# A change to a kernel

A Trainium2 kernel in raw Bass. Each change is traced through the code before it is run; then its result is given, and at the end why.

## The inputs

From the reference program:

~~~python
kernel_name = 'mk_prb_d1_jaxref_r8_0222c1'
~~~

The reference program's inputs, by name, type and shape:

~~~text
L0_attn_q_input: float32 [4, 512, 256]
L0_attn_Wq: float32 [256, 256]
L0_attn_bq: float32 [256]
L0_attn_Wk: float32 [16, 256]
L0_attn_bk: float32 [16]
L0_attn_Wv: float32 [16, 256]
L0_attn_bv: float32 [16]
L0_attn_Wo: float32 [256, 256]
L0_attn_bo: float32 [256]
L0_ffn_w_router: float32 [256, 32]
L0_ffn_corr_bias: float32 [32]
L0_ffn_gate_w: float32 [32, 256, 176]
L0_ffn_up_w: float32 [32, 256, 176]
L0_ffn_down_w: float32 [32, 176, 256]
L0_ffn_sh_gate_w: float32 [256, 352]
L0_ffn_sh_up_w: float32 [256, 352]
L0_ffn_sh_down_w: float32 [352, 256]
~~~

## The kernel

This version passes the check below. Parts that the changes do not touch are left out, as marked.

~~~python
from contextlib import ExitStack
import numpy as np
import concourse.bass as bass
from concourse import mybir
F32 = mybir.dt.float32
BF16 = mybir.dt.bfloat16
F16 = mybir.dt.float16
U32 = mybir.dt.uint32
I32 = mybir.dt.int32
ALU = mybir.AluOpType
ACT = mybir.ActivationFunctionType
AX = mybir.AxisListType.X
P = 128
B, T, D = 4, 512, 256
NTOK = B * T
NT = NTOK // P
IT = T // P
KC = D // P
NH, HD = 16, 16
E, M = 32, 176
MC = M // 2
G, GE = 8, 4
TOPK = 6
K0 = 64
VRK = K0 + HD
LAST = 2
NPB = 3
NOB = 5
WCOL = KC * 2 * M + 2 * D
GU = KC * 2 * M
SUB = 2
SR = P // SUB
NSLOT = ((NTOK * TOPK) // SR + E - 1 + SUB - 1) // SUB
FULL = NTOK + P
ROUNDS = NSLOT // 2
assert NSLOT % 2 == 0
TOKEN = D + E
ROW = TOKEN + 4
HUGE = 3e38
BIG = 1e30
EPS = 1e-5
SCALE = 0.25
ST_GROUP = 4
NG = NH // ST_GROUP
NPX = 4
NXN = 8
NXG = 8
NY = 6
AHEAD = 4
NST = 4
S_BANKS, O_BANK, X_BANK = (4, 5), 6, 7
HEADS_SUM = 8
QP, KP = (0, 0, 1, 1, 0, 2), (0, 1, 0, 1, 2, 0)
X_CUTS = ((0, 2), (2, 4), (4, 8), (8, 12), (12, 16))
SH = ((0, P), (P, P), (2 * P, 2 * M - 2 * P))
DIES = ((18, 21), (21, 25), (25, 27), (27, 30), (30, 31), (31, 32))
NPAD = 4
EARLY_ROUTING, EARLY_CLEARS = 10, 18
CLEARED = (NSLOT + NPAD - 1) // NPAD
COPIED = 4
ZEROED = NTOK // (NPAD * P)
INITS = COPIED + SUB * 2 + 2 * (SUB - 1) * ZEROED + IT
NIX = 8
NCP = 2
PIECES = 8
TAIL_ORDER = (0, 1, 3, 2)
ROUND = float(1 << 23)
class Once:
    def __init__(self, eng):
        self.eng, self.top = eng, {}
    def wait_ge(self, sem, value):
        if value > self.top.get(id(sem), 0):
            self.top[id(sem)] = value
            self.eng.wait_ge(sem, value)
class Chain:
    def __init__(self, sem):
        self.sem, self.n = sem, 0
    def mark(self, ins):
        ins.then_inc(self.sem, 1)
        self.n += 1
        return self.n
class Plan:
    def __init__(self):
        self.steps, self.nth, self.kinds = [], {}, {}
        self.used, self.last_of = {}, [None] * 8
        self.count = [0] * 9
        self.before = {}
    def add(self, kind, *args):
        self.kinds[kind] = self.kinds.get(kind, 0) + 1
        self.nth[(kind, *args)] = self.kinds[kind]
        self.steps.append((kind, *args))
    def bank(self, key, *banks, speaker=None):
        self.before[key] = [u for u in dict.fromkeys(self.last_of[k] for k in banks) if u]
        speaker = banks[0] if speaker is None else speaker
        self.count[speaker] += 1
        self.used[key] = (speaker, self.count[speaker])
        for k in banks:
            self.last_of[k] = self.used[key]
def merged(a, b):
    out, j = [], 0
    for i, f in enumerate(a):
        out.append(f)
        upto = len(b) * (i + 1) // len(a)
        out += b[j:upto]
        j = upto
    return out
def proj_steps(*units):
    out = []
    for i in range(len(units) + 2):
        out += [(f"proj{n + 1}", *units[i - n]) for n in range(3) if 0 <= i - n < len(units)]
    return out
def max_steps(b):
    if b == 0:
        return [("maxu", b, i, h0, nh, 2) for i, nh in enumerate((4, 2, 1, 1)) for h0 in range(0, NH, nh * 2)]
    return [("maxu", b, i, h0, nh, 1) for g in range(NG) for i, nh in enumerate((4, 2, 1, 1))
            for h0 in range(g * ST_GROUP, (g + 1) * ST_GROUP, nh)]
def gate_steps(b):
    out = []
    for c in range(len(SH)):
        out += [("gate", b, c), *([("gated", b, c - 1)] if c else []), ("up", b, c)]
    return out + [("gated", b, len(SH) - 1)]
def send_steps(t0, t1):
    out = []
    for t in range(t0, t1):
        out += [("fetch", u) for u in (range(4) if t == 0 else [t + 3]) if u < NT]
        out += [("send", t, k) for k in range(TOPK)]
    return out
def load_steps(e0, e1):
    return [("load", e) for e in range(e0, e1)]
def attend_steps(streams):
    out, late, due = [], None, []
    for b in range(B):
        place, done = 0, [0] * len(streams[b])
        def filler():
            nonlocal place
            place += 1
            for n, (p0, p1, steps) in enumerate(streams[b]):
                upto = max(0, min(len(steps), -(-len(steps) * (place - p0) // (p1 - p0))))
                out.extend(steps[done[n]:upto])
                done[n] = max(done[n], upto)
        for g in range(NG):
            for j in range(IT):
                for half in range(2 if T - j * P > 256 else 1):
                    out.append(("S", b, g, j, half))
                    if half == 0:
                        filler()
                filler()
                out.extend(due[0] if due else [])
                due = due[1:]
                if late is not None:
                    out.append(("PV", *late))
                    if late[2] == IT - 1:
                        due = [[("heads", *late[:2])], []]
                        if late[1] == NG - 1:
                            due += [[("attT", late[0], 0)], [("attT", late[0], 1)]]
                filler()
                late = (b, g, j)
            if b + 2 < B:
                out.append(("stack", b + 2, g))
        assert done == [len(s) for _, _, s in streams[b]], (b, done)
    return out + [("PV", *late)]
def slots_of(j):
    return range(2 * j, 2 * j + 2) if 0 <= j < ROUNDS else ()
def make_plan():
    steps = [("stats", 0), ("stats", 1), ("norm", 0), ("rows_act", 0), ("stats", 2), ("norm", 1), ("rows_act", 1),
             ("stats", 3)]
    first = [(0, KC), (0, 0), (0, 1)]
    steps += [("proj1", *u) for u in first] + [("norm", 2), ("norm", 3), ("rows", 2), ("rows", 3), ("stats", 4), ("stats", 5)]
    steps += [("proj2", *u) for u in first] + [("gate", 0, 0), ("up", 0, 0), ("norm", 4), ("rows", 4), ("stats", 6)]
    steps += [("proj3", *u) for u in first] + [("stack", 0, 0), ("gate", 0, 1), ("up", 0, 1), ("norm", 5), ("rows", 5)]
    steps += [("stats", 7), ("norm", 6), ("rows", 6), ("norm", 7), ("rows", 7), ("gated", 0, 0), ("gated", 0, 1), ("masks",)]
    steps += [("gate", 0, 2), ("up", 0, 2), ("values", 0), ("gated", 0, 2)]
    steps += proj_steps((1, KC), (1, 0), (1, 1)) + [("values", 1), ("stack", 1, 0)]
    clears = [("clear", n) for n in range(CLEARED)]
    routing = [*[("groups", n) for n in range(3)], ("group_max",), *[("gtop", n) for n in range(4)], ("rmask",),
               *[("mtop", n) for n in range(4)], ("combine",), ("totals",), ("ranks",), ("offsets",), ("slot_experts",),
               *[("places", n) for n in range(6)]]
    steps += gate_steps(1)[:7]
    early = proj_steps((2, KC), (3, KC)) + [("values", 2), ("values", 3), ("sigmoid",)]
    later = gate_steps(1)[7:] + proj_steps((2, 0), (2, 1)) + gate_steps(2) + proj_steps((3, 0), (3, 1))
    others = early + merged(later, routing[:EARLY_ROUTING])
    steps += merged(merged(max_steps(0), others), clears[:EARLY_CLEARS])
    last = gate_steps(3)
    steps += [("clamp", 0)] + last[:4] + [("mrows", 0)] + last[4:6] + [("max_out", 0)] + last[6:] + [("warm",)]
    sends = send_steps(0, NT)
    third = len(sends) * 2 // 5
    streams = [
        [(0, 36, max_steps(1) + [("clamp", 1), ("mrows", 1)]), (38, 39, [("max_out", 1)]), (1, 42, routing[EARLY_ROUTING:]),
         (2, 36, merged(merged(clears[EARLY_CLEARS:], [("copy", n) for n in range(COPIED)]),
                        [("zero", n) for n in range(2 * ZEROED)]))],
        [(0, 36, max_steps(2) + [("clamp", 2), ("mrows", 2)]), (38, 39, [("max_out", 2)]), (14, 46, [("down", 0, i) for i in range(IT)]),
         (3, 48, sends[:third]), (8, 48, load_steps(0, DIES[0][0]))],
        [(0, 36, max_steps(3) + [("clamp", 3), ("mrows", 3)]), (38, 39, [("max_out", 3)]), (14, 40, [("down", 1, i) for i in range(IT)]),
         (0, 48, sends[third:2 * third]), (43, 44, load_steps(*DIES[0]))],
        [(14, 26, [("down", 2, i) for i in range(IT)]), (0, 28, sends[2 * third:]), (1, 2, load_steps(*DIES[1])),
         (14, 15, load_steps(*DIES[2])), (27, 28, load_steps(*DIES[3])), (35, 36, load_steps(*DIES[4])),
         (16, 17, [("spread",)]), (20, 21, [("experts",)]), (38, 39, [("first_rows",)]), (46, 47, load_steps(*DIES[5]))],
    ]
    steps += attend_steps(streams)
    steps += [("sa", 0), ("sa", 1), ("heads", B - 1, NG - 1), ("sa", 2), ("sa", 3), ("sb", 0), ("sb", 1),
              ("attT", B - 1, 0), ("attT", B - 1, 1)]
    plan = Plan()
    scores = maxes = singles = firsts = 0
    for kind, *a in steps:
        plan.add(kind, *a)
        if kind == "norm":
            for t in (2 * a[0], 2 * a[0] + 1):
                plan.bank(("norm", t), t % (4 if t < 8 else 2))
        elif kind in ("proj1", "values", "gate", "up"):
            plan.bank(("proj" if kind == "proj1" else kind, *a), 4 + firsts % 4)
            firsts += 1
        elif kind == "maxu" and a[0] == 0:
            plan.bank(("maxu", *a), 2 * (maxes % 2), 2 * (maxes % 2) + 1)
            maxes += 1
        elif kind in ("sa", "sb"):
            plan.bank((kind, *a), 2 * (kind == "sb") + a[0] % 2)
        elif kind in ("maxu", "down", "attT", "totals", "ranks", "experts"):
            plan.bank((kind, *a), S_BANKS[singles % 2])
            singles += 1
        elif kind in ("mrows", "heads"):
            plan.bank((kind, *a), X_BANK)
        elif kind == "S":
            plan.bank(("S", *a), 2 * (scores % 2), 2 * (scores % 2) + 1)
            scores += 1
        elif kind == "PV" and a[2] == 0:
            plan.bank(("O", a[0], a[1]), O_BANK, speaker=HEADS_SUM)
    for j in range(1, ROUNDS + 1):
        for i in slots_of(j + 1):
            plan.bank(("sa", i), i % 2)
        for i in slots_of(j - 1):
            plan.bank(("sc", i), 4 + i % 2)
        for i in slots_of(j):
            plan.bank(("sb", i), 2 + i % 2)
        for i in slots_of(j - 1):
            plan.bank(("sd", i), 6 + i % 2)
    for n in range(IT // 2):
        plan.bank(("tail", n), n)
    return plan
def build(nc, x, first, proj, tables, shared, sdn, wts, out):
    plan = make_plan()
    nth, used, before = plan.nth, plan.used, plan.before
    with ExitStack() as ctx:
        def sb(name, shape, dt=F32):
            return ctx.enter_context(nc.sbuf_tensor(name, shape, dt))
        def sbv(name, shape, dt=F32):
            return sb(name, shape, dt)[tuple(slice(None) for _ in shape)]
        def sem(name):
            return ctx.enter_context(nc.semaphore(name))
        def sems(name, n):
            return [sem(f"{name}{i}") for i in range(n)]
        weights = sb("weights", [P, E * WCOL])
        top = [E * WCOL - 37288]
        def carve(shape, dt=F32, parts=P):
            n = int(np.prod(shape))
            words = (n * mybir.dt.size(dt) + 31) // 32 * 8
            v = weights[0:parts, top[0]:top[0] + words]
            top[0] += words
            if dt != F32:
                v = v.bitcast(dt)
            v = v[:, 0:n]
            names = "abcd"[:len(shape)]
            if len(shape) > 1:
                v = v.rearrange(f"p ({' '.join(names)}) -> p {' '.join(names)}", **dict(zip(names, shape)))
            return v
        def parted(whole, shapes):
            at, views = 0, []
            for shape in shapes:
                n = int(np.prod(shape))
                v = whole[:, at:at + n]
                views.append(v.rearrange("p (a b) -> p a b", b=shape[-1]) if len(shape) > 1 else v)
                at += n
            assert at == whole.shape[1]
            return views
        xnT = sb("xnT", [P, KC, NTOK])
        attT = sb("attT", [P, KC, NTOK])
        first_sb = sb("first_sb", [P, P + 8 + SUB + 1 + E])
        id_sb, col_sb, sub_sb, part_sb, iota_sb = parted(first_sb, ((P,), (8,), (SUB,), (1,), (E,)))
        ecol = sbv("ecol", [P, SUB])
        shared_sb = sb("shared_sb", [P, D + KC * D + KC * 4 * M])
        bo_sb, wo_sb, sgu_sb = parted(shared_sb, ((D,), (KC, D), (KC, 4 * M)))
        last_hidden = sbv("last_hidden", [P, len(SH), T])
        first_k = sbv("first_k", [P, T], BF16)
        mask_sb = sbv("mask_sb", [P, 5, P], BF16)
        sdn_sb = sb("sdn_sb", [P, len(SH), D])
        posu = sbv("posu", [P, NT, 8], U32)
        stage = sbv("stage", [P, NST, ROW])
        v_sb = sbv("v_sb", [P, NT, 2 * HD])
        mx = sbv("mx", [P, 2, NH, IT])
        mrow = sbv("mrow", [P, 3, P])
        slot_rows = mrow.rearrange("p a b -> p (a b)")
        spread = slot_rows[:, 0:P]
        erow = slot_rows[0:1, 0:SUB * P].bitcast(I32).rearrange("p (q s) -> p q s", q=SUB)
        eid = slot_rows[:, SUB * P:SUB * P + NSLOT]
        mpart = sbv("mpart", [P, 2, 3, P], BF16)
        lrec = sbv("lrec", [P, 2, IT, ST_GROUP])
        q32 = carve([NPB, T])
        parts_sb = carve([NPB, 3, T], BF16)
        vr_sb = carve([2, T])
        stats = carve([NT, 6])
        mv = carve([NT, 2])
        rstd = carve([NT])
        half_neg = carve([NT])
        sh_act = carve([2, T])
        pexp_first = [carve([2, T]) for _ in range(NPX)]
        proj_sb = carve([KC * D + KC * VRK + KC + 1 + HD + E])
        wq_sb, wvrk_sb, bq_sb, bk_sb, bv_sb, cb_sb = parted(
            proj_sb, ((KC, D), (KC, VRK), (KC,), (1,), (HD,), (E,)))
        tables_sb = carve([E * NT + E * E + 5 * P])
        jc_sb, ltri_sb, masks32 = parted(tables_sb, ((E, NT), (E, E), (5, P)))
        pad_flat = carve([NPAD * ROW])
        pad_sb = pad_flat.rearrange("p (i c) -> p i c", i=NPAD)
        pad_token = pad_flat.bitcast(U32).rearrange("p (i c) -> p i c", i=NPAD)[:, :, TOKEN]
        scores = carve([NT, E])
        sfc = carve([NT, E + 2])
        pairs = carve([6, NT, G])
        gsum = carve([NT, G + 4])
        top8 = carve([NT, 8])
        gsel = carve([NT, G + 4])
        masked = carve([NT, E + 2])
        picked = carve([NT, E + 2])
        sel = carve([NT, E])
        selb = carve([NT, E], BF16)
        comb_flat = carve([NT * (ROW - D)])
        comb = comb_flat.rearrange("p (t e) -> p t e", t=NT)
        comb_token = comb_flat.bitcast(U32).rearrange("p (t e) -> p t e", t=NT)[:, :, E]
        cnt = carve([E])
        cmp_a = carve([E, E])
        ntile = carve([E])
        ends = carve([E])
        offs = carve([E])
        pos = carve([NT, E])
        pos8 = carve([NT, 8])
        ecmp = carve([SUB, E])
        ntile_raw = carve([2, E])
        assert top[0] >= DIES[0][0] * WCOL
        dies = []
        def until(start, *key):
            dies.append((start, top[0], key))
        start = top[0]
        xin = carve([NT, D])
        xin_flat = xin.rearrange("p t d -> p (t d)")
        hidden = [xin_flat[:, n:n + len(SH) * T].rearrange("p (c t) -> p c t", t=T) for n in (0, NT * D // 2)]
        until(start, "down", 1, IT - 1)
        start = top[0]
        qs = [carve([NH, T], BF16)]
        until(start, "S", 2, NG - 1, IT - 1, 0)
        start = top[0]
        ks = [first_k, carve([T], BF16), carve([T], BF16)]
        xn = carve([NXN, D])
        until(start, "attT", 2, 1)
        start = top[0]
        hidden += [carve([len(SH), T]), last_hidden]
        until(start, "down", 2, IT - 1)
        start = top[0]
        qs.append(carve([NH, T], BF16))
        for g in range(NG):
            dies.append((start + g * ST_GROUP * T // 2, start + (g + 1) * ST_GROUP * T // 2, ("S", 3, g, IT - 1, 0)))
        assert top[0] == E * WCOL
        early_rows = attT[:, 0, 0:2 * T].rearrange("p (a b) -> p a b", a=2)
        o_sb = [xn[:, 0:4, :].rearrange("p (a b) d -> p a (b d)", a=2)] * (B - 1) + [early_rows]
        att = [xn[:, 4:8, :]] * (B - 1) + [attT[:, 1, 0:2 * T].rearrange("p (a b) -> p a b", a=IT)]
        sgu_flat = sgu_sb.rearrange("p a b -> p (a b)")
        ores = [sgu_flat[:, i * D:(i + 1) * D] for i in range(NOB)]
        pexp_later = [xnT[:, :, i * T:(i + 1) * T] for i in range(NPX)]
        slot_at = [0]
        xflat = xnT[:, :, :].rearrange("p a b -> p (a b)")
        def slot_view(n):
            v = xflat[:, slot_at[0]:slot_at[0] + n]
            slot_at[0] += n
            return v
        xg = [stage[:, i, :] for i in range(NST)] + [slot_view(ROW) for _ in range(NXG - NST)]
        xgT = [slot_view(D).rearrange("p (a b) -> p a b", a=KC) for _ in range(4)]
        sg = [slot_view(M) for _ in range(2)]
        hh = [slot_view(M) for _ in range(2)]
        hT = [slot_view(2 * P).rearrange("p (a b) -> p a b", a=2) for _ in range(2)]
        index = slot_view(NIX).bitcast(U32)
        weight = slot_view(NIX * (E + 1)).rearrange("p (a b) -> p a b", a=NIX)
        assert slot_at[0] <= KC * NTOK
        rows_of_two = [(c, D * i) for c in range(KC) for i in range(IT)]
        ys = [attT[:, c, at:at + D] for c, at in rows_of_two[:NY]]
        second_gu = [attT[:, :, 2 * T:2 * T + 2 * M], sgu_flat[:, 0:GU].rearrange("p (a b) -> p a b", a=KC)]
        second_dn = [sgu_flat[0:MC, GU:GU + 2 * D], attT[0:MC, 1, 2 * D:4 * D]]
        bank = ctx.enter_context(nc.psum_tensor("bank", [P, 8, 512], F32))
        rows_d = nc.dram_tensor("rows_d", [NTOK, ROW], F32).ap()
        q_d = nc.dram_tensor("q_d", [B, 3, D, T], BF16).ap()
        k_d = nc.dram_tensor("k_d", [B, 3, HD, T], BF16).ap()
        xg_d = nc.dram_tensor("xg_d", [CLEARED * NPAD * P, ROW], F32).ap()
        acc_d = [nc.dram_tensor(f"acc_d{i}", [SUB * FULL, D], F32).ap() for i in range(2)]
        x_v = x.rearrange("(t p) d -> p t d", p=P)
        filled, emptied = sems("filled", 8), sems("emptied", 9)
        x_in = sems("x_in", len(X_CUTS))
        first_in, proj_in, tables_in, shared_in, sdn_in = [
            sem(n) for n in ("first_in", "proj_in", "tables_in", "shared_in", "sdn_in")]
# ... lines 394 to 414 left out
        pad_ready, sigmoid_done, silu_done = [sem(n) for n in ("pad_ready", "sigmoid_done", "silu_done")]
        proj_units = [s[1:] for s in plan.steps if s[0] == "proj1"]
        score_units = [s[1:] for s in plan.steps if s[0] == "S"]
        sub_by = {u: "dve" if u[0] == 0 or u[1] == KC else "pool" for u in proj_units}
        sub_nth = {u: sum(sub_by[v] == sub_by[u] for v in proj_units[:i + 1]) for i, u in enumerate(proj_units)}
# ... lines 420 to 423 left out
        def heads_of(j, half):
            if T - j * P > 256:
                return (2 * half, 2 * half + 1), 1
            return (0, 1, 2, 3), 2
        def pexp_of(b, u):
            return (pexp_first if b == 0 else pexp_later)[u % NPX]
        def acc_of(i):
            return i % 2 if i < NSLOT - LAST else 0
        def slot_before(i):
            return next((j for j in range(i - 1, -1, -1) if acc_of(j) == acc_of(i)), None)
        def piece(h):
            return slice(h * NT * D // PIECES, (h + 1) * NT * D // PIECES)
        def part_of(a, q):
            n = SUB * a + q
            return weights[:, n * NT * D:(n + 1) * NT * D]
        def tokens_of(rows, h, n=1):
            b, t = TAIL_ORDER[h // 2], h % 2 * IT // 2
            return rows[b * T:(b + 1) * T, :].rearrange("(p t) d -> p (t d)", t=IT)[:, t * D:(t + n * IT // 2) * D]
        def load_parts(eng, w, q):
            for a in (1, 0):
                last = max(i for i in range(NSLOT) if acc_of(i) == a)
                w.wait_ge(added[last % NY], 16 * (last // NY + 1))
                k, n = used["sd", NSLOT - 1]
                w.wait_ge(filled[k], n)
                for h in range(0, PIECES, a + 1):
                    eng.dma_start(part_of(a, q)[:, h * D * 2:(h + a + 1) * D * 2],
                                  tokens_of(acc_d[a][q * FULL:(q + 1) * FULL], h, a + 1)).then_inc(part_in[a * PIECES + h], 16)
        def sync_program(eng):
# ... lines 452 to 454 left out
            def rows(g):
                w.wait_ge(norm_done, 2 * g + 2)
                s = 2 * g % NXN
                eng.dma_start(rows_d[2 * g * P:(2 * g + 2) * P, 0:D].rearrange("(t p) d -> p t d", p=P),
                              xn[:, s:s + 2, :]).then_inc(row_out[g % 4], 16)
            def split_out(b, c):
                u = (b, c)
                i = qk_nth[u] % NPB
                r, n = (0, P) if c < KC else (K0, HD)
                w.wait_ge(low_done[sub_by[u]], sub_nth[u])
                dst = q_d[b, :, c * P:(c + 1) * P, :] if c < KC else k_d[b]
                eng.dma_start(dst.rearrange("a p t -> p a t"), parts_sb[r:r + n, i]).then_inc(qk_out[i], 16)
# ... lines 467 to 481 left out
            def clear(n):
                w.wait_ge(pad_ready, 1)
                eng.dma_start(xg_d[n * NPAD * P:(n + 1) * NPAD * P, :].rearrange("(p i) c -> p i c", i=NPAD),
                              pad_sb).then_inc(cleared, 16)
            def fetch(t):
                if t == 0:
                    w.wait_ge(comb_out, 16)
                    for i in range(4):
                        w.wait_ge(row_out[i], 32)
                w.wait_ge(sent[t % NST], 16 * TOPK * (t // NST))
                eng.dma_start(stage[:, t % NST, :], rows_d[t * P:(t + 1) * P, :]).then_inc(fetched[t % NST], 16)
# ... lines 493 to 510 left out
            def store(b, i):
                k, n = used["down", b, i]
                t = b * IT + i
                w.wait_ge(emptied[k], n)
                eng.dma_start(acc_d[0][t * P:(t + 1) * P, :], ores[t % NOB]).then_inc(stored[t % NOB], 16)
            def load_rows(i):
                if i < NST:
                    for n in range(NST):
                        w.wait_ge(sent[n], 16 * TOPK * NT // NST)
                elif i < NXG:
                    w.wait_ge(pv_done, B * NG * IT)
                if i >= NXG:
                    k, n = used["sa", i - NXG]
                    w.wait_ge(filled[k], n)
                    w.wait_ge(weight_done, i - NXG + 1)
                eng.dma_start(xg[i % NXG], xg_d[i * P:(i + 1) * P, :]).then_inc(gathered[i % NXG], 16)
            for kind, *a in plan.steps:
                if kind == "rows":
                    rows(*a)
# ... lines 530 to 555 left out
                elif kind == "load":
                    load(*a)
                elif kind == "down":
                    store(*a)
                elif kind == "first_rows":
# ... lines 561 to 569 left out
        def scalar_program(eng):
            w, own = Once(eng), Chain(act_step)
            def load_const(dst, src, done):
                eng.dma_start(dst, src).then_inc(done, 16)
            load_const(first_sb[:, :], first, first_in)
            load_const(proj_sb, proj, proj_in)
            def turned_tokens(g):
                for t in (2 * g, 2 * g + 1):
                    k, n = used["norm", t]
                    w.wait_ge(filled[k], n)
                    eng.copy(xnT[:, :, t * P:(t + 1) * P],
                             bank[:, k, 0:D].rearrange("p (a b) -> p a b", a=KC)).then_inc(emptied[k], 1)
            def rows(g):
                w.wait_ge(norm_done, 2 * g + 2)
                s = 2 * g % NXN
                eng.dma_start(rows_d[2 * g * P:(2 * g + 2) * P, 0:D].rearrange("(t p) d -> p t d", p=P),
                              xn[:, s:s + 2, :]).then_inc(row_out[g % 4], 16)
# ... lines 587 to 609 left out
            def split_mid(b, c):
                i = qk_nth[b, c] % NPB
                r, m = (0, P) if c < KC else (K0, HD)
                w.wait_ge(rest_done[sub_by[b, c]], sub_nth[b, c])
                eng.copy(parts_sb[r:r + m, i, 1, :], q32[r:r + m, i, :]).then_inc(mid_done, 1)
            def logits(b):
                k, n = used["values", b]
                vr = bank[:, k, 0:IT * (HD + E)].rearrange("p (t c) -> p t c", t=IT)
                w.wait_ge(filled[k], n)
                w.wait_ge(values_done, b + 1)
                eng.copy(scores[:, b * IT:(b + 1) * IT, :], vr[:, :, HD:HD + E]).then_inc(emptied[k], 1)
            def sigmoids():
                k, n = used["values", B - 1]
                w.wait_ge(emptied[k], n)
                flat = scores.rearrange("p t e -> p (t e)")
                eng.activation(flat, flat, ACT.Sigmoid).then_inc(sigmoid_done, 1)
            def exps(b, g, j, half):
                k, n = used["S", b, g, j, half]
                u = px_of[b, g, j, half]
                wide = (T - j * P) * heads_of(j, half)[1]
                if b == 0:
                    for i in range(4):
                        w.wait_ge(row_out[i], 32)
                if u >= NPX:
                    w.wait_ge(pv_done, nth[("PV", *score_units[u - NPX][:3])])
                w.wait_ge(filled[k], n)
                eng.activation(pexp_of(b, u)[:, :, 0:wide], bank[:, k:k + 2, 0:wide], ACT.Exp).then_inc(emptied[k], 1)
            def head_rows(b, g):
                at = b * NG + g
                if at >= 2:
                    k2, n2 = used["heads", (at - 2) // NG, (at - 2) % NG]
                    w.wait_ge(filled[k2], n2)
                w.wait_ge(pv_done, nth["PV", b, g, IT - 1])
                eng.copy(o_sb[b][:, g % 2, :], bank[:, O_BANK, :]).then_inc(emptied[HEADS_SUM], 1)
            def turned_heads(b, half):
                k, n = used["attT", b, half]
                w.wait_ge(filled[k], n)
                eng.copy(attT[:, :, b * T + half * 2 * P:b * T + (half + 1) * 2 * P].rearrange("p c (i t) -> p i c t", t=P),
                         bank[:, k, :].rearrange("p (i c t) -> p i c t", i=2, c=KC)).then_inc(emptied[k], 1)
            def max_rows(b):
                w.wait_ge(mpart_done, b + 1)
                for j in range(3):
                    eng.dma_start(qs[b % 2][96 + j:97 + j, :, :].rearrange("p h (i t) -> p (h i) t", t=P),
                                  mpart[0:NH * IT, b % 2, j, :]).then_inc(max_in[b % 2], 16)
            def gate(b, c):
                k, n = used["gate", b, c]
                u = len(SH) * b + c
                m = SH[c][1]
                if u >= 2:
                    k3, n3 = used["up", (u - 2) // len(SH), (u - 2) % len(SH)]
                    w.wait_ge(emptied[k3], n3)
                w.wait_ge(filled[k], n)
                eng.activation(sh_act[0:m, u % 2, :], bank[0:m, k, :], ACT.Silu).then_inc(emptied[k], 1)
            def slot_turned(i):
                k, n = used["sa", i]
                if i >= 4:
                    k2, n2 = used["sb", i - 4]
                    w.wait_ge(filled[k2], n2)
                w.wait_ge(filled[k], n)
                eng.copy(xgT[i % 4], bank[:, k, 0:D].rearrange("p (a b) -> p a b", a=KC)).then_inc(emptied[k], 1)
            def slot_silu(i):
                k, n = used["sb", i]
                if i >= 2:
                    k2, n2 = used["sb", i - 2]
                    w.wait_ge(emptied[k2], n2)
                w.wait_ge(filled[k], n)
                eng.activation(sg[i % 2], bank[:, k, 0:M], ACT.Silu).then_inc(silu_done, 1)
            def slot_turned_hidden(i):
                k, n = used["sc", i]
                if i >= 2:
                    k2, n2 = used["sd", i - 2]
                    w.wait_ge(filled[k2], n2)
                w.wait_ge(filled[k], n)
                eng.copy(hT[i % 2][0:MC], bank[0:MC, k, 0:2 * P].rearrange("p (a b) -> p a b", a=2)).then_inc(emptied[k], 1)
            def slot_scaled(i):
                k, n = used["sd", i]
                w.wait_ge(added[i % NY], 16 * (i // NY))
                w.wait_ge(weight_done, i + 1)
                w.wait_ge(filled[k], n)
                eng.activation(ys[i % NY], bank[:, k, 0:D], ACT.Copy, scale=weight[:, i % NIX, E:]).then_inc(emptied[k], 1)
            for kind, *a in plan.steps:
                if kind == "norm":
                    turned_tokens(*a)
# ... lines 693 to 708 left out
                elif kind == "sigmoid":
                    sigmoids()
                elif kind == "warm":
                    eng.activation(lrec[:, 0, 0, 0:1], col_sb[:, 0:1], ACT.Exp, scale=-1.0)
                elif kind == "S":
# ... lines 714 to 718 left out
                elif kind == "gate":
                    gate(*a)
                elif kind == "max_out":
                    max_rows(*a)
                elif kind == "sa":
# ... lines 724 to 736 left out
        def vector_program(eng):
# ... lines 738 to 741 left out
            def constants_ready():
                w.wait_ge(first_in, 16)
                w.wait_ge(dve_step, 1)
                eng.tensor_copy(pad_token, col_sb[:, 4:8]).then_inc(pad_ready, 1)
            def token_numbers():
                w.wait_ge(tables_in, 16)
                w.wait_ge(pool_ready, 6)
                eng.tensor_scalar(comb_token, jc_sb[:, 0, :], col_sb[:, 0:1], None, ALU.add).then_inc(tokens_ready, 1)
            def statistics(g):
                piece = next(n for n, (t0, t1) in enumerate(X_CUTS) if t0 <= 2 * g < t1)
                w.wait_ge(x_in[piece], 16)
                for t in (2 * g, 2 * g + 1):
                    own.mark(eng.bn_stats(stats[:, t, :], xin[:, t, :]))
                for t in (2 * g, 2 * g + 1):
                    w.wait_ge(dve_step, own.n - 1 + t % 2)
                    ins = eng.bn_aggr(mv[:, t, :], stats[:, t, :])
                ins.then_inc(stats_done, 1)
            def normalize(g):
                for t in (2 * g, 2 * g + 1):
                    if t >= NXN:
                        k, n = used["norm", t - NXN]
                        w.wait_ge(filled[k], n)
                        w.wait_ge(row_out[g % 4], 16)
                    w.wait_ge(stats_done, g + 1)
                    w.wait_ge(rstd_done, g + 1)
                    eng.tensor_scalar(xn[:, t % NXN, :], xin[:, t, :], mv[:, t, 0:1], rstd[:, t:t + 1],
                                      ALU.subtract, ALU.mult).then_inc(norm_done, 1)
            def split_rest(b, c):
                i, u = qk_nth[b, c] % NPB, qk_nth[b, c]
                r, m = (0, P) if c < KC else (K0, HD)
                q3 = q32[r:r + m, i, :]
                w.wait_ge(high_done, u + 1)
                eng.tensor_tensor(q3, q3, parts_sb[r:r + m, i, 0, :], ALU.subtract).then_inc(rest_done["dve"], 1)
            def split_low(b, c):
                i, u = qk_nth[b, c] % NPB, qk_nth[b, c]
                r, m = (0, P) if c < KC else (K0, HD)
                w.wait_ge(mid_done, u + 1)
                eng.tensor_tensor(parts_sb[r:r + m, i, 2, :], q32[r:r + m, i, :], parts_sb[r:r + m, i, 1, :],
                                  ALU.subtract).then_inc(low_done["dve"], 1)
            def values(b):
                k, n = used["values", b]
                vr = bank[:, k, 0:IT * (HD + E)].rearrange("p (t c) -> p t c", t=IT)
                w.wait_ge(pool_ready, 2)
                w.wait_ge(filled[k], n)
                eng.tensor_tensor(v_sb[:, b * IT:(b + 1) * IT, 0:HD], vr[:, :, 0:HD],
                                  bv_sb.unsqueeze(1).to_broadcast([P, IT, HD]), ALU.add).then_inc(values_done, 1)
            def maximum(b, i, h0, nh, pair):
                k, n = used["maxu", b, i, h0, nh, pair]
                if b >= 2:
                    k2, n2 = used["mrows", b - 2]
                    w.wait_ge(filled[k2], n2)
                w.wait_ge(filled[k], n)
                wide = nh * (i + 1) * P
                eng.tensor_reduce(
                    mx[:, b % 2, h0:h0 + nh * pair, i].rearrange("p (k h) -> p k h", k=pair),
                    bank[:, k:k + pair, 0:wide].rearrange("p k (h s) -> p k h s", h=nh), AX, ALU.max).then_inc(emptied[k], 1)
            def clamp(b):
                k, n = used[max_steps(b)[-1]]
                w.wait_ge(emptied[k], n)
                eng.tensor_scalar(mx[:, b % 2], mx[:, b % 2], -BIG / 10, -1.0, ALU.max, ALU.mult).then_inc(clamp_done, 1)
            def max_parts(b):
                k, n = used["mrows", b]
                i, rows = b % 2, NH * IT
                w.wait_ge(filled[k], n)
# ... lines 806 to 832 left out
            def top(src, dst, done, quarter):
                ts = range(IT * quarter, IT * quarter + IT)
                for t in ts:
                    own.mark(eng.max(top8[:, t, :], src[:, t, :]))
                w.wait_ge(dve_step, own.n)
                for t in ts:
                    ins = eng.match_replace(dst[:, t, :], top8[:, t, :], src[:, t, :], HUGE)
                ins.then_inc(done, 1)
            def counts():
                k, n = used["totals",]
                w.wait_ge(filled[k], n)
                eng.tensor_reduce(cnt, bank[:, k, :].rearrange("p (t e) -> p e t", e=E), AX, ALU.add).then_inc(emptied[k], 1)
            def ranks():
                k, n = used["ranks",]
                w.wait_ge(filled[k], n)
                eng.tensor_copy(pos, bank[:, k, :].rearrange("p (t e) -> p t e", e=E)).then_inc(emptied[k], 1)
                k, n = used["totals",]
                w.wait_ge(emptied[k], n)
                own.mark(eng.tensor_scalar(ntile_raw[:, 0], cnt, (SR - 1) / 2, 1.0 / SR, ALU.add, ALU.mult))
                w.wait_ge(dve_step, own.n)
                own.mark(eng.tensor_scalar(ntile_raw[:, 1], ntile_raw[:, 0], ROUND, None, ALU.add))
                w.wait_ge(dve_step, own.n)
                eng.tensor_scalar(ntile, ntile_raw[:, 1], -ROUND, None, ALU.add).then_inc(ntile_done, 1)
            def slot_experts():
                w.wait_ge(ends_ready, 1)
                w.wait_ge(first_in, 16)
                for q in range(SUB):
                    ins = eng.tensor_scalar(ecmp[:, q], ends, sub_sb[:, q:q + 1], None, ALU.is_le)
                own.mark(ins)
                w.wait_ge(dve_step, own.n)
                own.mark(eng.tensor_reduce(ecol[:, 0:SUB], ecmp, AX, ALU.add))
                w.wait_ge(dve_step, own.n)
                eng.tensor_scalar(ecol[:, 0:SUB], ecol[:, 0:SUB], float(E - 1), None, ALU.min).then_inc(slot_experts_done, 1)
            def spread_experts():
                w.wait_ge(slot_experts_done, 1)
                eng.tensor_copy(spread.rearrange("p (q r) -> p q r", q=SUB),
                                ecol[:, 0:SUB].unsqueeze(2).to_broadcast([P, SUB, SR])).then_inc(spread_ready, 1)
            def expert_numbers():
                k, n = used["experts",]
                w.wait_ge(filled[k], n)
                eng.tensor_copy(erow, bank[0:1, k, 0:SUB * P].rearrange("p (q s) -> p q s", q=SUB))
                eng.tensor_copy(eid, bank[:, k, SUB * P:SUB * P + NSLOT]).then_inc(emptied[k], 1)
            def places(n):
                k6 = slice(0, TOPK)
                if 1 <= n < 5:
                    w.wait_ge(places_ready, 1)
                    for t in range(IT * (n - 1), IT * n):
                        ins = eng.max(pos8[:, t, :], pos[:, t, :])
                    own.mark(ins)
                elif n == 5:
                    w.wait_ge(dve_step, own.n)
                    eng.tensor_scalar(posu[:, :, k6], pos8[:, :, k6], -1.0, None, ALU.add).then_inc(places_done, 1)
            def gated(b, c):
                (k, n), (k2, n2) = used["gate", b, c], used["up", b, c]
                m, u = SH[c][1], len(SH) * b + c
                w.wait_ge(emptied[k], n)
                w.wait_ge(filled[k2], n2)
                eng.tensor_tensor(hidden[b][0:m, c, :], sh_act[0:m, u % 2, :], bank[0:m, k2, :],
                                  ALU.mult).then_inc(emptied[k2], 1)
            def with_bias(b, i):
                k, n = used["down", b, i]
                t = b * IT + i
                w.wait_ge(stored[t % NOB], 16 * (t // NOB))
                w.wait_ge(shared_in, 16)
                w.wait_ge(filled[k], n)
                eng.tensor_tensor(ores[t % NOB], bank[:, k, 0:D], bo_sb, ALU.add).then_inc(emptied[k], 1)
            def slot_gated(i):
                k, n = used["sb", i]
                if i >= 2:
                    k2, n2 = used["sc", i - 2]
                    w.wait_ge(filled[k2], n2)
                w.wait_ge(silu_done, i + 1)
                eng.tensor_tensor(hh[i % 2], sg[i % 2], bank[:, k, M:2 * M], ALU.mult).then_inc(emptied[k], 1)
            def slot_weight(i):
                w.wait_ge(gathered[i % NXG], 16 * (i // NXG + 1))
                if i >= NIX:
                    w.wait_ge(added[(i - NIX) % NY], 16 * ((i - NIX) // NY + 1))
                eng.tensor_scalar(index[:, i % NIX:i % NIX + 1], xg[i % NXG][:, TOKEN:TOKEN + 1].bitcast(U32),
                                  part_sb, None, ALU.add)
                own.mark(eng.scalar_tensor_tensor(weight[:, i % NIX, 0:E], iota_sb, eid[:, i:i + 1],
                                                  xg[i % NXG][:, D:TOKEN], ALU.is_equal, ALU.mult))
                w.wait_ge(dve_step, own.n)
                eng.tensor_reduce(weight[:, i % NIX, E:], weight[:, i % NIX, 0:E], AX, ALU.add).then_inc(weight_done, 1)
            second = {}
            def second_gate_up(i):
                if i == 0:
                    k2, n2 = used["experts",]
                    w.wait_ge(emptied[k2], n2)
                    k2, n2 = used["down", B - 2, IT - 1]
                    w.wait_ge(filled[k2], n2)
                    for t in range((B - 1) * IT):
# ... lines 924 to 931 left out
            def second_down(i):
                if i == 1:
                    k, n = used["attT", B - 1, 1]
                    w.wait_ge(filled[k], n)
                if i >= NCP:
                    k, n = used["sd", i - NCP]
                    w.wait_ge(filled[k], n)
                eng.tensor_copy(second_dn[i % NCP], weights[0:MC, bass.ds(second[i] * WCOL + GU, 2 * D)]
                                ).then_inc(second_dn_done, 1)
            for kind, *a in plan.steps:
                if kind == "stats":
                    statistics(*a)
# ... lines 944 to 951 left out
                elif kind == "maxu":
                    maximum(*a)
                elif kind == "clamp":
                    clamp(*a)
                elif kind == "mrows":
                    max_parts(*a)
                elif kind == "heads":
# ... lines 959 to 986 left out
                elif kind == "gated":
                    gated(*a)
                elif kind == "down":
                    with_bias(*a)
                elif kind == "sa" and a[0] < 2:
# ... lines 992 to 1006 left out
            def add_parts(a, h):
                w.wait_ge(part_in[a * PIECES + h // (a + 1) * (a + 1)], 16 * SUB)
                return eng.tensor_tensor(part_of(a, 0)[:, piece(h)], part_of(a, 0)[:, piece(h)], part_of(a, 1)[:, piece(h)], ALU.add)
# ... lines 1010 to 1021 left out
        def gpsimd_program(eng):
# ... lines 1023 to 1026 left out
            def deviations(g):
                ts = slice(2 * g, 2 * g + 2)
                w.wait_ge(stats_done, g + 1)
                own.mark(eng.tensor_scalar(rstd[:, ts], mv[:, ts, 1], EPS, None, ALU.add))
                w.wait_ge(pool_ready, 1)
                w.wait_ge(pool_step, own.n)
                eng.tensor_tensor(rstd[:, ts], rstd[:, ts], half_neg[:, ts], ALU.pow).then_inc(rstd_done, 1)
            def split_rest(b, c):
                i, u = qk_nth[b, c] % NPB, qk_nth[b, c]
                w.wait_ge(high_done, u + 1)
                eng.tensor_tensor(q32[:, i, :], q32[:, i, :], parts_sb[:, i, 0, :],
                                  ALU.subtract).then_inc(rest_done["pool"], 1)
            def split_low(b, c):
                i, u = qk_nth[b, c] % NPB, qk_nth[b, c]
                w.wait_ge(mid_done, u + 1)
                eng.tensor_tensor(parts_sb[:, i, 2, :], q32[:, i, :], parts_sb[:, i, 1, :],
                                  ALU.subtract).then_inc(low_done["pool"], 1)
            def group_pairs(n):
                if n == 0:
                    w.wait_ge(sigmoid_done, 1)
                    w.wait_ge(proj_in, 16)
                    w.wait_ge(pool_ready, 6)
                    own.mark(eng.tensor_tensor(sfc[:, :, 0:E], scores, cb_sb.unsqueeze(1).to_broadcast([P, NT, E]), ALU.add))
                    w.wait_ge(pool_step, own.n)
                for i, (a, c) in enumerate((((0, 1), (0, 2)), ((0, 3), (1, 2)), ((1, 3), (2, 3)))[n]):
                    eng.tensor_tensor(pairs[:, 2 * n + i], grp[:, :, :, a], grp[:, :, :, c], ALU.add).then_inc(pairs_ready, 1)
            def group_mask():
                w.wait_ge(gtop_done, 4)
                own.mark(eng.tensor_scalar(gsel[:, :, 0:G], gsel[:, :, 0:G], HUGE, None, ALU.is_ge))
                w.wait_ge(pool_step, own.n)
                own.mark(eng.tensor_scalar(gsel[:, :, 0:G], gsel[:, :, 0:G], -1.0, BIG, ALU.add, ALU.mult))
                w.wait_ge(pool_step, own.n)
                eng.tensor_tensor(masked[:, :, 0:E].rearrange("p t (g k) -> p t g k", k=GE), grp,
                                  gsel[:, :, 0:G].unsqueeze(3).to_broadcast([P, NT, G, GE]), ALU.add).then_inc(masked_ready, 1)
            def combine():
                w.wait_ge(mtop_done, 4)
                own.mark(eng.tensor_scalar(sel, picked[:, :, 0:E], HUGE, None, ALU.is_ge))
                w.wait_ge(pool_step, own.n)
                eng.tensor_copy(selb, sel).then_inc(selb_ready, 1)
                eng.tensor_tensor(comb[:, :, 0:E], sel, scores, ALU.mult).then_inc(comb_ready, 1)
            def offsets():
                w.wait_ge(ntile_done, 1)
                eng.tensor_tensor(cmp_a, ltri_sb, ntile.unsqueeze(1).to_broadcast([P, E, E]), ALU.mult).then_inc(below_ready, 1)
                w.wait_ge(below_done, 1)
                eng.tensor_tensor(ends, offs, ntile, ALU.add).then_inc(ends_ready, 1)
                eng.tensor_scalar(offs, offs, float(SR), 1.0, ALU.mult, ALU.add).then_inc(offs_ready, 1)
            def places():
                k, n = used["ranks",]
                w.wait_ge(emptied[k], n)
                w.wait_ge(offs_ready, 1)
                own.mark(eng.tensor_tensor(pos, pos, offs.unsqueeze(1).to_broadcast([P, NT, E]), ALU.add))
                w.wait_ge(pool_step, own.n)
                eng.tensor_tensor(pos, pos, sel, ALU.mult).then_inc(places_ready, 1)
            pace = 0
            def send(t, k):
                if t == 0 and k == 0:
                    w.wait_ge(cleared, 16 * CLEARED)
                    w.wait_ge(places_done, 1)
                w.wait_ge(fetched[t % NST], 16 * (t // NST + 1))
                w.wait_ge(pv_done, pace)
                eng.indirect_dma_start(
                    out=xg_d[:, :], out_offset=bass.IndirectOffsetOnAxis(ap=posu[:, t, k:k + 1], axis=0),
                    in_=stage[:, t % NST, :], in_offset=None).then_inc(sent[t % NST], 16)
            for kind, *a in plan.steps:
                if kind == "stats":
                    if a[0] == 1:
# ... lines 1093 to 1132 left out
        def tensor_program(eng):
            w = Once(eng)
            def turn_tokens(g):
                w.wait_ge(first_in, 16)
                for t in (2 * g, 2 * g + 1):
                    k, n = used["norm", t]
                    for k2, n2 in before["norm", t]:
                        w.wait_ge(emptied[k2], n2)
                    w.wait_ge(norm_done, t + 1)
                    for c in range(KC):
                        ins = eng.transpose(bank[:, k, c * P:(c + 1) * P], xn[:, t % NXN, c * P:(c + 1) * P], id_sb)
                    ins.then_inc(filled[k], 1)
# ... lines 1145 to 1158 left out
            def turn_values(b):
                k, n = used["values", b]
                for k2, n2 in before["values", b]:
                    w.wait_ge(emptied[k2], n2)
                k2, n2 = used["proj", b, KC]
                w.wait_ge(emptied[k2], n2)
                for i in range(IT):
                    ins = eng.transpose(bank[:, k, i * (HD + E):(i + 1) * (HD + E)],
                                        vr_sb[0:HD + E, b % 2, i * P:(i + 1) * P], id_sb[0:HD + E, 0:HD + E])
                ins.then_inc(filled[k], 1)
# ... lines 1169 to 1186 left out
            def turn_max(b):
                k, n = used["mrows", b]
                for k2, n2 in before["mrows", b]:
                    w.wait_ge(emptied[k2], n2)
                w.wait_ge(clamp_done, b + 1)
                eng.transpose(bank[0:NH * IT, k, 0:P], mx[:, b % 2].rearrange("p h i -> p (h i)"),
                              id_sb).then_inc(filled[k], 1)
# ... lines 1194 to 1225 left out
            def turn_heads(b, g):
                k, n = used["heads", b, g]
                k2, n2 = used["O", b, g]
                for k3, n3 in before["heads", b, g]:
                    w.wait_ge(emptied[k3], n3)
                w.wait_ge(emptied[k2], n2)
                for i in range(IT):
                    ins = eng.transpose(bank[:, k, i * P:(i + 1) * P], o_sb[b][:, g % 2, i * P:(i + 1) * P], id_sb)
                ins.then_inc(filled[k], 1)
            def turn_attention(b, half):
                k, n = used["attT", b, half]
                for k2, n2 in before["attT", b, half]:
                    w.wait_ge(emptied[k2], n2)
                k2, n2 = used["heads", b, NG - 1]
                w.wait_ge(emptied[k2], n2)
                for i in range(2 * half, 2 * half + 2):
                    for c in range(KC):
                        ins = eng.transpose(bank[:, k, ((i % 2) * KC + c) * P:((i % 2) * KC + c + 1) * P],
                                            att[b][:, i, c * P:(c + 1) * P], id_sb)
                ins.then_inc(filled[k], 1)
            def totals():
                k, n = used["totals",]
                for k2, n2 in before["totals",]:
                    w.wait_ge(emptied[k2], n2)
                w.wait_ge(selb_ready, 1)
                eng.matmul(bank[:, k, :], mask_sb[:, 4, :], selb2, start=True, stop=True).then_inc(filled[k], 1)
# ... lines 1252 to 1262 left out
            def expert_row():
                k, n = used["experts",]
                for k2, n2 in before["experts",]:
                    w.wait_ge(emptied[k2], n2)
                w.wait_ge(spread_ready, 1)
                for q in range(SUB):
                    eng.matmul(bank[0:1, k, q * P:(q + 1) * P], ecol[:, q:q + 1], id_sb, start=True, stop=True)
                eng.transpose(bank[:, k, SUB * P:(SUB + 1) * P], spread, id_sb).then_inc(filled[k], 1)
# ... lines 1271 to 1281 left out
            def shared_rows(b, tokens, out_rows, first):
                for c, (_, m) in enumerate(SH):
                    k2, n2 = used["up", b, c]
                    w.wait_ge(emptied[k2], n2)
                    eng.matmul(out_rows, hidden[b][0:m, c, tokens], sdn_sb[0:m, c, :],
                               start=first and c == 0, stop=False, skip_group_check=True)
            def attended_rows(b, tokens, out_rows):
                k2, n2 = used["attT", b, 1]
                w.wait_ge(emptied[k2], n2)
                for c in range(KC):
                    ins = eng.matmul(out_rows, attT[:, c, b * T:(b + 1) * T][:, tokens], wo_sb[:, c, :],
                                     start=False, stop=(c == KC - 1), skip_group_check=True)
                return ins
            def down(b, i):
                k, n = used["down", b, i]
                for k2, n2 in before["down", b, i]:
                    w.wait_ge(emptied[k2], n2)
                w.wait_ge(sdn_in, 16)
                tokens = slice(i * P, (i + 1) * P)
                shared_rows(b, tokens, bank[:, k, 0:D], True)
                attended_rows(b, tokens, bank[:, k, 0:D]).then_inc(filled[k], 1)
            def last_down(n):
                k, m = used["tail", n]
                for k2, n2 in before["tail", n]:
                    w.wait_ge(emptied[k2], n2)
                for i in range(2):
                    tokens = slice(2 * n + i, T, IT)
                    shared_rows(B - 1, tokens, bank[:, k, i * D:(i + 1) * D], i == 0)
                    ins = attended_rows(B - 1, tokens, bank[:, k, i * D:(i + 1) * D])
                ins.then_inc(filled[k], 1)
            def slot_turn(i):
                k, n = used["sa", i]
                for k2, n2 in before["sa", i]:
                    w.wait_ge(emptied[k2], n2)
                w.wait_ge(gathered[i % NXG], 16 * (i // NXG + 1))
                for c in range(KC):
                    ins = eng.transpose(bank[:, k, c * P:(c + 1) * P], xg[i % NXG][:, c * P:(c + 1) * P], id_sb)
                ins.then_inc(filled[k], 1)
# ... lines 1320 to 1340 left out
            def slot_turn_hidden(i):
                k, n = used["sc", i]
                for k2, n2 in before["sc", i]:
                    w.wait_ge(emptied[k2], n2)
                k2, n2 = used["sb", i]
                w.wait_ge(emptied[k2], n2)
                for c in range(2):
                    ins = eng.transpose(bank[0:MC, k, c * P:(c + 1) * P], hh[i % 2][:, c * MC:(c + 1) * MC], id_sb)
                ins.then_inc(filled[k], 1)
            def slot_down(i):
# ... lines 1351 to 1363 left out
                ins.then_inc(filled[k], 1)
            for kind, *a in plan.steps:
                if kind == "norm":
                    turn_tokens(*a)
# ... lines 1368 to 1371 left out
                elif kind == "maxu":
                    scores_by_row(*a)
                elif kind == "mrows":
                    turn_max(*a)
                elif kind == "S":
# ... lines 1377 to 1389 left out
                elif kind in ("gate", "up"):
                    gate_up(kind, *a)
                elif kind == "down":
                    down(*a)
                elif kind == "sa":
                    slot_turn(*a)
# ... lines 1396 to 1414 left out
def chunked(a, k):
    return np.ascontiguousarray(a.reshape(k, a.shape[0] // k, -1).transpose(1, 0, 2))
def side_by_side(*parts):
    return np.concatenate([p.reshape(P, -1) for p in parts], 1)
# ... lines 1419 to 1436 left out
def kernel(**inputs):
# ... lines 1438 to 1440 left out
    def rows(v):
        return np.broadcast_to(v, (P, v.shape[0]))
# ... lines 1443 to 1447 left out
    arrays = dict(
        x=a["q_input"].reshape(NTOK, D),
        first=side_by_side(c["ident"], c["col"]),
        proj=side_by_side(chunked(a["Wq"].reshape(NH, HD, D).transpose(1, 0, 2).reshape(D, D).T, KC),
# ... lines 1452 to 1454 left out
                          np.tile(a["bk"], P // HD), rows(a["bv"]), rows(a["corr_bias"])),
# ... lines 1456 to 1461 left out
    args = [nc.dram_tensor(k, v.shape, mybir.dt.from_np(v.dtype), kind="ExternalInput").ap()
            for k, v in arrays.items()]
    y = nc.dram_tensor("out_y", (NTOK, D), F32, kind="ExternalOutput").ap()
# ... lines 1465 to 1468 left out
~~~

## The check

Each version is built for the chip and then run in the instruction-level simulator with its race detector on. The run must end, and the outputs must be finite and agree with the reference within bounds. A version can fail by a data race, a semaphore race, a deadlock, NaN or inf, wrong values, a read of memory that it has not written, or a refusal by the build. The simulator fills memory that was never written with NaN and refuses most reads of bytes that still belong to an earlier tile.

## Change 1, to the kernel above

~~~diff
--- before.py
+++ after.py
@@ -181,16 +181,16 @@
     others = early + merged(later, routing[:EARLY_ROUTING])
     steps += merged(merged(max_steps(0), others), clears[:EARLY_CLEARS])
     last = gate_steps(3)
-    steps += [("clamp", 0)] + last[:4] + [("mrows", 0)] + last[4:6] + [("max_out", 0)] + last[6:] + [("warm",)]
+    steps += [("clamp", 0)] + last[:2] + [last[3], ("mrows", 0), last[2], ("max_out", 0)] + last[4:] + [("warm",)]
     sends = send_steps(0, NT)
     third = len(sends) * 2 // 5
     streams = [
-        [(0, 36, max_steps(1) + [("clamp", 1), ("mrows", 1)]), (38, 39, [("max_out", 1)]), (1, 42, routing[EARLY_ROUTING:]),
+        [(0, 36, max_steps(1) + [("clamp", 1)]), (37, 38, [("mrows", 1)]), (39, 40, [("max_out", 1)]), (1, 42, routing[EARLY_ROUTING:]),
          (2, 36, merged(merged(clears[EARLY_CLEARS:], [("copy", n) for n in range(COPIED)]),
                         [("zero", n) for n in range(2 * ZEROED)]))],
-        [(0, 36, max_steps(2) + [("clamp", 2), ("mrows", 2)]), (38, 39, [("max_out", 2)]), (14, 46, [("down", 0, i) for i in range(IT)]),
+        [(0, 36, max_steps(2) + [("clamp", 2)]), (37, 38, [("mrows", 2)]), (39, 40, [("max_out", 2)]), (14, 46, [("down", 0, i) for i in range(IT)]),
          (3, 48, sends[:third]), (8, 48, load_steps(0, DIES[0][0]))],
-        [(0, 36, max_steps(3) + [("clamp", 3), ("mrows", 3)]), (38, 39, [("max_out", 3)]), (14, 40, [("down", 1, i) for i in range(IT)]),
+        [(0, 36, max_steps(3) + [("clamp", 3)]), (37, 38, [("mrows", 3)]), (39, 40, [("max_out", 3)]), (14, 40, [("down", 1, i) for i in range(IT)]),
          (0, 48, sends[third:2 * third]), (43, 44, load_steps(*DIES[0]))],
         [(14, 26, [("down", 2, i) for i in range(IT)]), (0, 28, sends[2 * third:]), (1, 2, load_steps(*DIES[1])),
          (14, 15, load_steps(*DIES[2])), (27, 28, load_steps(*DIES[3])), (35, 36, load_steps(*DIES[4])),
~~~

### Trace

1. The hunks, in order.
   - Prologue line: `gate_steps(3)` is re-sliced around `("mrows", 0)` and `("max_out", 0)`. It touches bank 6 (`X_BANK`), banks 4 to 7 of gate/up, `sh_act`, `mpart`, and the order of waits on TensorE and ScalarE.
   - Streams of batches 0, 1 and 2: `mrows` leaves the (0, 36) stream for (37, 38), and `max_out` moves from (38, 39) to (39, 40). It touches bank 6, the alternation of `S_BANKS`, `mx`, `mpart`, `qs` and `max_in`.

2. Are all gate steps still emitted once? With three chunks the list is 0 gate0, 1 up0, 2 gate1, 3 gated0, 4 up1, 5 gate2, 6 gated1, 7 up2, 8 gated2. The new order is `last[:2]`, 3, mrows, 2, max_out, then 4 to 8. All nine appear, and each gated follows its gate and up.

3. Banks in the prologue. Earlier firsts number 12 proj1, 4 values and 18 gate/up, so 34. gate0 gets 4+34%4 = 6, up0 7, gate1 4, up1 5, gate2 6, up2 7. The order among firsts is unchanged. `mrows 0` takes bank 6 after gate0, and `turn_max` waits `emptied[k2]` from its `before` list, which is gate0's silu. gate2's `before` is then mrows 0. The lines of `gate_up` are left out, so its use of `before` is unseen; the pairing gate0, mrows, gate2 is the same as in the old order.

4. Does a cycle arise there?
   - ScalarE: silu gate0, silu gate1, then `max_rows(0)`, which waits `mpart_done` 1, then silu gate2.
   - VectorE: clamp, gated0, `max_parts(0)`, gated1, gated2.
   - TensorE: gate0, up0, turn_max, gate1, up1, gate2.
   - `max_parts` needs `filled[6]` from turn_max, which needs `clamp_done` 1 and the silu of gate0. Both precede the blocking `max_rows`. gated0 needs silu gate0 and up0, again earlier. Each wait points to an earlier plan step, so the cycle does not form.

5. `sh_act` reuse: gate0, gate1, gate2 have u = 9, 10, 11. gate2 writes slot 1, which gated0 reads; `w.wait_ge(emptied[k3], n3)` names up (3, 0), whose increment is gated0's. gate1 waits up (2, 2). Moving gated0 earlier only eases this.

6. Places per batch: 4 groups × 4 j × 3 `filler()` calls = 48. For (37, 38) with one step, place 37 gives 0 and place 38 gives 1; (39, 40) emits at place 40. The first stream has 44 maxima plus clamp = 45 over 36 places: place 1 gives 2, place 18 gives 23, place 36 gives 45. So clamp lands at 36, mrows at 38, max_out at 40, all within 48, and the closing assert holds.

7. Does bank 6 meet `heads` in a new order? heads for group g-1 is emitted after place 12g+5: 5 (previous batch), 17, 29, 41. mrows was at 36, between 29 and 41, and at 38 it still is. `turn_heads` and `turn_max` both wait `before`, so the uses serialize; `emptied[6]` increments follow one another.

8. `S_BANKS` alternation: 45 instead of 46 steps shifts some maxima against down and ranks. `singles` is counted as the plan is built and `used`/`before` follow it. Evacuations read `used[...]`, such as `used["down", b, i]`, so no printed line hard-codes the old bank. `clamp` waits on `used[max_steps(b)[-1]]`, still the last maximum.

9. Can the late `max_out` stall for ever? At place 40 ScalarE stands after exps of S (b, 3, 1, 0). mrows at 38 needs TensorE to pass scores whose exps are earlier in the plan, plus heads evacuation from 29. VectorE reaches `max_parts` with earlier work only. `("S", b+1, 0, ...)` comes after place 48, so its max rows are issued before it needs them. The lines of `scores_by_key` that wait for `max_in` are left out.

10. Overwrites: `max_rows(2)` writes rows 96 to 98 of `qs[0]`, read by the batch-0 scores. `mpart_done` 3 follows `max_parts(2)`, which waits `filled` of mrows 2, a TensorE step behind all batch-0 scores. The Trainium skill's TensorE page states that MATMULs complete in program order, which orders the reads. `mx` slot b%2 is guarded in `maximum` by `filled` of mrows b-2, which still lies in an earlier phase: mrows 0 in the prologue, mrows 1 in batch 0. `spread`, which shares `mrow`, is in batch 3, after mrows 3 at place 38 of batch 2.

11. Weighing: nothing printed breaks. The riskiest access is the transpose of mrows 0 into bank 6 between gate0 and gate2; `for k2, n2 in before["mrows", b]` with its wait closes the first side. The omitted dispatch loops leave some doubt. The forecast is a pass.

Verdict before the run: it passes the check (chance of passing: 91 in 100).

### Result

The version passed the check. It also gave the right result on a Trainium2 chip.

## Why change 1 passed

A near version deadlocked:

~~~text
DeadlockException: Deadlock detected!
simulate(): machine quiescent with 18 timeline(s) still parked — deadlock:
  core 0 I-153: parked on SemWait { wait: SyncWait { sync_type: semaphore, id: 229, ant_name: Some("comb_ready"), wait_mode: sem_ge_imm, wait_value: Some(1), wait_reg: None }, receive_overhead_ns: 0 }
  core 0 I-2699: parked on SemWait { wait: SyncWait { sync_type: semaphore, id: 107, ant_name: Some("filled7"), wait_mode: sem_ge_imm, wait_value: Some(10), wait_reg: None }, receive_overhead_ns: 7 }
[cut]
~~~

From that version to this one:

~~~diff
--- before.py
+++ after.py
@@ -182,5 +182,5 @@
     steps += merged(merged(max_steps(0), others), clears[:EARLY_CLEARS])
     last = gate_steps(3)
-    steps += [("clamp", 0)] + last[:2] + [("mrows", 0)] + last[2:4] + [("max_out", 0)] + last[4:] + [("warm",)]
+    steps += [("clamp", 0)] + last[:2] + [last[3], ("mrows", 0), last[2], ("max_out", 0)] + last[4:] + [("warm",)]
     sends = send_steps(0, NT)
     third = len(sends) * 2 // 5
~~~

`S_BANKS, O_BANK, X_BANK = (4, 5), 6, 7` puts `mrows` in bank 7. Of the 40 first-type bank uses, the 36th, `("up", 3, 0)`, is also bank 7, its ninth use there, so `("mrows", 0)` is the tenth. In `turn_max` TensorE waits for the users in `before["mrows", b]`, here up (3, 0). Its `emptied` increment comes from VectorE: `gated` ends in `.then_inc(emptied[k2], 1)`. VectorE's own `max_parts` waits `w.wait_ge(filled[k], n)`, which `turn_max` raises. VectorE must therefore run gated (3, 0) before `max_parts(0)`. `[last[3], ("mrows", 0), last[2], ...]` places `last[3]`, which is `("gated", 3, 0)`, first.

The near version has `last[:2] + [("mrows", 0)] + last[2:4]`: VectorE reaches `max_parts(0)` with the gated step behind it. The parked wait on `filled7` for 10 fits exactly that tenth use. The message names no engine; VectorE is the likely one. The `comb_ready` wait is likely downstream, since `combine` needs later `mtop` steps of VectorE.

TensorE's and ScalarE's relative orders of the printed steps are equal in both versions, which leaves VectorE's order. The rule comes from the code's waits and each engine's program order.

The trace in hindsight. The outcome was right by a wrong cause: the bank was misread. Step 1's "bank 6 (`X_BANK`)" and the "bank 6" of its second bullet are false: `X_BANK` is 7. Step 3's "`turn_max` waits ... gate0's silu" is false: it waits for up0's emptying, done by gated0, and "gate2's `before` is then mrows 0" should name up2. Its "`mrows 0` takes bank 6 after gate0" should be bank 7 after up0, and the pairing kept from the old order is up0, mrows, up2, not "gate0, mrows, gate2". Step 4's "`filled[6]`" should be `filled[7]`, and its "Both precede the blocking `max_rows`" rests on that silu where `turn_max` needs gated0; its listed VectorE order, gated0 before `max_parts(0)`, decides the case. Step 7's "bank 6" and "`emptied[6]`" should be 7; its place counts hold. Step 11's "bank 6 between gate0 and gate2" should be bank 7 between up0 and up2.

Steps 3 and 9 leaned on left-out lines of `gate_up` and `scores_by_key`; the pass settles those doubts for the simulator, and the chip's right result stands beside it.

To carry over. When plan steps that share a PSUM bank are reordered, resolve the bank constants by their tuple position, then check on each engine that the step which empties the previous use comes before that engine's wait for the next fill of the same bank.
